# A change to a kernel

A Trainium2 kernel in raw Bass. Each change is traced through the code before it is run; then its result is given, and at the end why.

## The inputs

From the reference program:

~~~python
kernel_name = 'mk_prb_d4_jaxref_r8_4963f0'
~~~

The reference program's inputs, by name, type and shape:

~~~text
L0_attn_hidden_states: float32 [2, 2048, 128]
L0_attn_in_proj_w: float32 [128, 512]
L0_attn_conv_w: float32 [256, 4]
L0_attn_conv_b: float32 [256]
L0_attn_x_proj_w: float32 [256, 96]
L0_attn_dt_proj_w: float32 [64, 256]
L0_attn_dt_proj_b: float32 [256]
L0_attn_dt_ln_w: float32 [64]
L0_attn_b_ln_w: float32 [16]
L0_attn_c_ln_w: float32 [16]
L0_attn_A_log: float32 [256, 16]
L0_attn_D_skip: float32 [256]
L0_attn_out_proj_w: float32 [256, 128]
L0_attn_input_ln_w: float32 [128]
L0_attn_pre_moe_ln_w: float32 [128]
L0_attn_gate_w: float32 [128, 512]
L0_attn_up_w: float32 [128, 512]
L0_attn_down_w: float32 [512, 128]
L0_ffn_gate_w: float32 [32, 128]
L0_ffn_expert_gate: float32 [32, 64, 128]
L0_ffn_expert_up: float32 [32, 64, 128]
L0_ffn_expert_down: float32 [32, 128, 64]
L0_ffn_shared_gate_w: float32 [64, 128]
L0_ffn_shared_up_w: float32 [64, 128]
L0_ffn_shared_down_w: float32 [128, 64]
L1_attn_attention_mask: int32 [4, 512]
L1_attn_Wk: float32 [128, 128]
L1_attn_bk: float32 [128]
L1_attn_Wka: float32 [128, 128]
L1_attn_bka: float32 [128]
L1_attn_Wv: float32 [128, 128]
L1_attn_bv: float32 [128]
L1_attn_gamma: float32 [128]
L1_attn_beta: float32 [128]
L1_ffn_router_w: float32 [128, 4]
L1_ffn_router_b: float32 [4]
L1_ffn_load_balancer: float32 [4]
L1_ffn_sw_w1: float32 [128, 512]
L1_ffn_sw_w3: float32 [128, 512]
L1_ffn_sw_w2: float32 [512, 128]
L1_ffn_me_eq_w: float32 [128, 128]
L1_ffn_me_eq_b: float32 [128]
L1_ffn_me_wv: float32 [128, 128]
L1_ffn_me_bv: float32 [128]
L1_ffn_me_wo: float32 [128, 128]
L1_ffn_me_bo: float32 [128]
L1_ffn_me_c1w: float32 [128, 256]
L1_ffn_me_c1b: float32 [256]
L1_ffn_me_c2w: float32 [256, 128]
L1_ffn_me_c2b: float32 [128]
L1_ffn_ce_syn_w: float32 [128, 128]
L1_ffn_ce_syn_b: float32 [128]
L1_ffn_ce_wv: float32 [128, 128]
L1_ffn_ce_bv: float32 [128]
L1_ffn_ce_wo: float32 [128, 128]
L1_ffn_ce_bo: float32 [128]
L1_ffn_ce_n1g: float32 [128]
L1_ffn_ce_n1b: float32 [128]
L1_ffn_ce_f1w: float32 [128, 256]
L1_ffn_ce_f1b: float32 [256]
L1_ffn_ce_f2w: float32 [256, 128]
L1_ffn_ce_f2b: float32 [128]
L1_ffn_ce_n2g: float32 [128]
L1_ffn_ce_n2b: float32 [128]
L1_ffn_ce_gen_w: float32 [128, 128]
L1_ffn_ce_gen_b: float32 [128]
L1_ffn_ml_w1: float32 [128, 512]
L1_ffn_ml_b1: float32 [512]
L1_ffn_ml_w2: float32 [512, 128]
L1_ffn_ml_b2: float32 [128]
L2_attn_qkv_w: float32 [384, 128]
L2_attn_proj_w: float32 [128, 128]
L2_attn_proj_b: float32 [128]
L2_attn_curvature: float32 [1, 4, 1, 1]
L2_ffn_weight: float32 [128, 128]
L3_attn_Wq: float32 [128, 128]
L3_attn_bq: float32 [128]
L3_attn_Wk: float32 [128, 128]
L3_attn_bk: float32 [128]
L3_attn_Wv: float32 [128, 128]
L3_attn_bv: float32 [128]
L3_attn_Wo: float32 [128, 128]
L3_attn_bo: float32 [128]
L3_ffn_Wq: float32 [128, 512]
L3_ffn_Wkv: float32 [128, 1024]
L3_ffn_Ws: float32 [128, 8]
L3_ffn_Wo: float32 [8, 64, 128]
L3_ffn_bo: float32 [8, 128]
~~~

## The kernel

This version passes the check below. Parts that the changes do not touch are left out, as marked.

~~~python
from contextlib import ExitStack, contextmanager
import numpy as np
import concourse.bass as bass
from concourse import mybir
F32 = mybir.dt.float32
BF16 = mybir.dt.bfloat16
ALU = mybir.AluOpType
ACT = mybir.ActivationFunctionType
AX = mybir.AxisListType
B, S, D = 2, 2048, 128
T = B * S
CH = 512
NC = T // CH
CPB = S // CH
# ... lines 15 to 19 left out
        self.at, n = {}, 0
# ... lines 21 to 56 left out
class Scope:
# ... lines 58 to 70 left out
    def sb(self, name, shape, dt=F32):
        return self.stack.enter_context(self.nc.sbuf_tensor(f"{self.name}_{name}", shape, dt))
    def ps(self, name, shape, dt=F32):
        return self.stack.enter_context(self.nc.psum_tensor(f"{self.name}_{name}", shape, dt))
    def sem(self, name):
        self.sems.append(self.nc.alloc_semaphore(f"{self.name}_{name}"))
        return self.sems[-1]
def wait(eng, sem, value, alone=None):
    eng.wait_ge(sem, value)
    if alone is not None:
        eng.sem_inc(alone, 1)
class Steps:
    def __init__(self, eng, sem):
        self.eng, self.sem, self.base, self.k = eng, sem, 0, 0
# ... lines 85 to 90 left out
        base = self.base + self.k
# ... lines 92 to 95 left out
        self.base, self.k = base + n * per, 0
def load(nc, name, pairs):
    with Scope(nc, name) as sc:
        loaded = sc.sem("loaded")
        with nc.Block() as block:
            @block.sync
            def _(sp):
                for dst, src in pairs:
                    sp.dma_start(dst, src).then_inc(loaded, 16)
                sp.wait_ge(loaded, 16 * len(pairs))
# ... lines 106 to 111 left out
        ps = sc.ps("ps", [128, NC * CH])
# ... lines 113 to 115 left out
        act_waits, dve_waits = sc.sem("act_waits"), sc.sem("dve_waits")
# ... lines 117 to 119 left out
            def _(pe):
                if center:
                    with pe.Fori(0, NC) as c:
                        pe.matmul(cols(ps[0:mean_w.shape[1], :], c), mean_w, cols(src, c), start=True, stop=True).then_inc(mean_ready, 1)
                with pe.Fori(0, NC) as c:
                    wait(pe, squared, c + 1)
                    pe.matmul(cols(ps[0:mean_w.shape[1], :], c), mean_w, cols(sq, c), start=True, stop=True).then_inc(var_ready, 1)
# ... lines 127 to 157 left out
        ps = sc.ps("ps", [128, NC * CH])
        ready, act_done, dve_done = sc.sem("ready"), sc.sem("act_done"), sc.sem("dve_done")
        counts = {"act": 0, "dve": 0}
        before = []
# ... lines 162 to 167 left out
        def place(job, b, k):
            pad = job.get("pad", 0)
            return job["dst"][:, bass.ds(b * (S + pad) + k * CH + pad, CH)]
# ... lines 171 to 213 left out
def expert_blocks(nc, name, src, blocks, weights, dst, resid, bias=None):
# ... lines 215 to 219 left out
        w_ps, o_ps = sc.ps("w_ps", [128, 2, CH]), sc.ps("o_ps", [128, CH])
        g_sb, h_sb = sc.sb("g_sb", [128, 2, CH]), sc.sb("h_sb", [128, 2, CH])
        gate_ready, factors_ready = sc.sem("gate_ready"), sc.sem("factors_ready")
        act_done, hid_done, own = sc.sem("act_done"), sc.sem("hid_done"), sc.sem("dve_step")
        down_done, out_free, pe_waits = sc.sem("down_done"), sc.sem("out_free"), sc.sem("pe_waits")
# ... lines 225 to 278 left out
    pad, RING = K_CONV - 1, 8
    with Scope(nc, "inconv") as sc:
        ps = sc.ps("ps", [128, RING, CH])
        made, copied, conv_step, conv_done, silu_done = (sc.sem(n) for n in ("made", "copied", "conv_step", "conv_done", "silu_done"))
        def place(c, shift):
            return slice((c // CPB) * (S + pad) + (c % CPB) * CH + shift, (c // CPB) * (S + pad) + (c % CPB) * CH + shift + CH)
# ... lines 285 to 331 left out
        own, added = sc.sem("dve_step"), sc.sem("added")
# ... lines 333 to 435 left out
        g_ps, u_ps, w_ps, o_ps = (sc.ps(n, [128, CH]) for n in ("g_ps", "u_ps", "w_ps", "o_ps"))
# ... lines 437 to 442 left out
        pool_waits, dve_waits, act_waits = (sc.sem(n) for n in ("pool_waits", "dve_waits", "act_waits"))
# ... lines 444 to 523 left out
                def emit(g):
                    for n in range(NE):
                        decays(g, n)
                        if known(g, n, 1):
                            sigmoid(*at(g, n, 1))
# ... lines 529 to 536 left out
                def weigh(g, n):
                    lasting(c_copied, blk(g, n) + 2)
                    for k in range(2):
                        lasting(scanned, u(g, n, k) + 3)
                        lasting(hc_used, u(g, n, k) + 1)
                        pool.tensor_tensor(hC[:, k, :], h[:, k, :], c_sb[:, :], ALU.mult).then_inc(hc_ready, 1)
# ... lines 543 to 545 left out
                def emit(g):
                    for n in range(NE):
                        weigh(g, n)
                        if known(g, n, 1):
                            silu(*at(g, n, 1))
# ... lines 551 to 574 left out
                def keep(g, n, k):
                    wait(dve, scanned, u(g, n, k) + 3)
                    dve.tensor_copy(carry[:, n + k * D_STATE:n + k * D_STATE + 1], h[:, k, CH - 1:CH]).then_inc(carried, 1)
# ... lines 578 to 640 left out
def build(nc, io):
    Scope.ended = []
    with ExitStack() as top:
        def keep(name, shape, dt=F32):
            return top.enter_context(nc.sbuf_tensor(name, shape, dt))
# ... lines 646 to 693 left out
        mm = pe.matmul(ps[:, t * n:(t + 1) * n], src[:, t * 128:(t + 1) * 128], w, start=True, stop=True)
    return mm
def top_mask(dve, steps, score, sel, k, e, tri, gt, eq, rank):
    other = score.unsqueeze(2).to_broadcast([128, NT, e, e])
# ... lines 698 to 709 left out
        ps = sc.ps("ps", [128, T], BF16)
        own, parts_done, turned, copied = sc.sem("dve_step"), sc.sem("parts_done"), sc.sem("turned"), sc.sem("copied")
# ... lines 712 to 726 left out
            def _(pe):
                pe.wait_ge(parts_done, 1)
                for q in range(NT // per):
                    for t in range(q * per, (q + 1) * per):
                        mm = pe.transpose(ps[0:3 * e, t * 128:(t + 1) * 128], parts[:, t, :], ident_b)
                    mm.then_inc(turned, 1)
# ... lines 733 to 735 left out
        score, work = sc.sb("score", [128, NT, NE0]), sc.sb("work", [128, NT, NE0])
# ... lines 737 to 739 left out
        ps = sc.ps("ps", [128, NT * NE0])
        own, logits_ready, scored = sc.sem("dve_step"), sc.sem("logits_ready"), sc.sem("scored")
        maxed = sc.sem("maxed")
        with nc.Block() as block:
            @block.tensor
            def _(pe):
                router_logits(pe, ps, src, router, NE0).then_inc(logits_ready, 1)
            @block.scalar
            def _(act):
                act.wait_ge(logits_ready, 1)
                act.activation(score[:, :, :].rearrange("p t e -> p (t e)"), ps[:, :], ACT.Sigmoid).then_inc(scored, 1)
# ... lines 751 to 775 left out
        at = p.at["router"][0]
# ... lines 777 to 783 left out
        own, weighted, act_steps = sc.sem("dve_step"), sc.sem("weighted"), sc.sem("act_step")
# ... lines 785 to 816 left out
        top, total = sc.sb("top", [128, NT, 1]), sc.sb("total", [128, NT, 1])
        ps, b_ps = sc.ps("ps", [128, NT * NE1]), sc.ps("b_ps", [128, len(biases), NE1])
        b_sb = sc.sb("b_sb", [128, len(biases), NE1])
        biases_ready = sc.sem("biases_ready")
        own, logits_ready, shifted, exped = sc.sem("dve_step"), sc.sem("logits_ready"), sc.sem("shifted"), sc.sem("exped")
        with nc.Block() as block:
            @block.tensor
            def _(pe):
                for k, b in enumerate(biases):
                    mm = pe.matmul(b_ps[:, k, :], ones_row, b, start=True, stop=True)
                mm.then_inc(biases_ready, 1)
                router_logits(pe, ps, src, router, NE1).then_inc(logits_ready, 1)
            @block.scalar
            def _(act):
                act.wait_ge(shifted, 1)
                act.activation(ex[:, :, :], rank[:, :, :], ACT.Exp).then_inc(exped, 1)
# ... lines 833 to 854 left out
        w_ps, o_ps = sc.ps("w_ps", [128, 2, n, CH]), sc.ps("o_ps", [128, 2, CH])
        o_sb = sc.sb("o_sb", [128, 2, CH])
        spread, out_ready, out_copied = sc.sem("spread"), sc.sem("out_ready"), sc.sem("out_copied")
        own, done = sc.sem("dve_step"), sc.sem("done")
# ... lines 859 to 870 left out
            def _(act):
                for c in range(NC):
                    act.wait_ge(out_ready, c + 1)
                    if c >= 2:
                        act.wait_ge(done, c - 1)
                    act.activation(o_sb[:, c % 2, :], o_ps[:, c % 2, :], ACT.Identity, bias=bias).then_inc(out_copied, 1)
# ... lines 877 to 899 left out
        ps = sc.ps("ps", [128, 8, CH])
# ... lines 901 to 945 left out
HEADS, HD = 16, 8
N_DOT, N_HYP = 6, 4
ST = S // 128
# ... lines 949 to 952 left out
        ps = sc.ps("ps", [128, NT * n])
        made, copied = sc.sem("made"), sc.sem("copied")
        with nc.Block() as block:
            @block.tensor
            def _(pe):
                for t in range(NT):
                    mm = pe.matmul(ps[:, t * n:(t + 1) * n], src[:, t * 128:(t + 1) * 128], w, start=True, stop=True)
                    if t % per == per - 1:
                        mm.then_inc(made, 1)
            @block.scalar
            def _(act):
                for q in range(NT // per):
                    act.wait_ge(made, q + 1)
                    act.activation(dst[:, q * per:(q + 1) * per, :],
                                   ps[:, q * CH:(q + 1) * CH].rearrange("p (t n) -> p t n", n=n), ACT.Copy).then_inc(copied, 1)
# ... lines 968 to 977 left out
        turned, sq = sc.sb("turned", [128, 2, CH]), sc.sb("sq", [128, 2, CH])
# ... lines 979 to 990 left out
                def project(n):
                    j, c = steps_of[n]
                    if n >= 2:
                        pe.wait_ge(rotated, n - 1)
                    pe.matmul(a_ps[:, n % 2, :], jobs[j]["w"], cols(xn, c), start=True, stop=True)
                    pe.matmul(t_ps[:, n % 2, :], jobs[j]["ws"], cols(xn, c), start=True, stop=True).then_inc(projected, 1)
# ... lines 997 to 1093 left out
        turned_sb = sc.sb("turned", [128, 3, 2, 128], BF16)
        ps = sc.ps("ps", [128, 3, 2, 128], BF16)
        own, split, turned, copied, stored = (sc.sem(k) for k in ("dve_step", "split", "turned_", "copied", "stored"))
# ... lines 1097 to 1111 left out
            def _(pe):
                pe.wait_ge(split, 1)
                for q in range(3):
                    for k, (o, w) in enumerate(pieces):
                        mm = pe.transpose(ps[0:w, q, k, :], parts[:, q, o:o + w], ident_b)
                    mm.then_inc(turned, 1)
            @block.sync
            def _(sp):
                sp.wait_ge(copied, len(pieces))
                for q in range(3):
                    for k, (o, w) in enumerate(pieces):
                        sp.dma_start(dram[q, o:o + w, :], turned_sb[0:w, q, k, :]).then_inc(stored, 16)
                sp.wait_ge(stored, 48 * len(pieces))
Q_STACK, K_STACK = (0, 0, 0, 1, 1, 2), (0, 1, 2, 0, 1, 0)
NP = len(Q_STACK)
def load_stacks(sp, q_dst, k_dst, qd, kd, head, b, sem, rows=HD, at=0):
# ... lines 1128 to 1133 left out
def causal_pass(nc, name, loads, rows, pairs, head0, values, o_dram, z_dram, mask_b, ident_b, chain=None):
    nh = 2 * len(STEPS)
    SP_RING, P_RING = 3, 4
# ... lines 1137 to 1139 left out
        P = sc.sb("P", [128, P_RING, 2, CH])
        o_sb = sc.sb("o_sb", [128, S])
        s_ps, o_ps = sc.ps("s_ps", [128, SP_RING, 2, CH]), sc.ps("o_ps", [128, CH])
        loaded, v_ready = [sc.sem(f"loaded{hp}") for hp in range(pairs)], sc.sem("v_ready")
        scored, exped, summed = sc.sem("scored"), sc.sem("exped"), sc.sem("summed")
        o_copied, o_stored, pool_step = sc.sem("o_copied"), sc.sem("o_stored"), sc.sem("pool_step")
        alone, sp_waits = sc.sem("pool_waits"), sc.sem("sp_waits")
# ... lines 1147 to 1240 left out
def paired_pass(nc, name, loads, rows, pairs, head0, values, o_dram, z_dram, mask_b, ident_b, ext):
    nh = 2 * len(STEPS)
    SP_RING, P_RING, M_RING, PER_N = 2, 4, 3, 2
# ... lines 1244 to 1252 left out
        P = sc.sb("P", [128, P_RING, 2, CH])
        o_sb = sc.sb("o_sb", [128, 2, S])
        mu = sc.sb("mu", [128, 2, ST, CPB])
        s_ps, m_ps, o_ps = sc.ps("s_ps", [128, SP_RING, 2, CH]), sc.ps("m_ps", [128, M_RING, CH]), sc.ps("o_ps", [128, CH])
        loaded, m_loaded = [sc.sem("loaded0"), sc.sem("loaded1")], [sc.sem("m_loaded0"), sc.sem("m_loaded1")]
        v_ready, filled, cleared = sc.sem("v_ready"), sc.sem("filled"), sc.sem("cleared")
        scored, exped, summed = sc.sem("scored"), sc.sem("exped"), sc.sem("summed")
        m_scored, reduced, kept = sc.sem("m_scored"), sc.sem("reduced"), sc.sem("kept")
        o_copied, o_stored = sc.sem("o_copied"), [sc.sem("o_stored0"), sc.sem("o_stored1")]
        n_dma, m_dma = [0], [0]
        def half(c, n=64):
            return slice(64 * c, 64 * c + n)
# ... lines 1265 to 1521 left out
                def shift(n):
                    qc, _, lo = STEPS[n // 2]
                    half = n % 2
                    dve.wait_ge(logged, hp * nh + (n + 1))
                    dve.tensor_tensor(u[:, n % 4, :, lo:], u[:, n % 4, :, lo:], mb[:, qc, 2 * half:2 * half + 2, lo:],
                                      ALU.subtract).then_inc(shifted, 1)
# ... lines 1528 to 1567 left out
                def score(hp, n):
                    lo = STEPS[n // 2][2]
                    at = u[:, n % 4, :, lo:]
                    act.wait_ge(scaled, hp * nh + (n + 1))
                    steps(act.activation(at, at, ACT.Ln))
                    act.activation(at, at, ACT.Exp, scale=-1.0).then_inc(logged, 1)
# ... lines 1574 to 1591 left out
NH3, DH3, TOP3 = 8, 64, 3
def column_softmax_sums(nc, qd, kd, r_dram, xn, side_weights, side_dram):
    NHD, G, RING, E_RING, LAG = B * 16, 8, 3, 12, 11
    HALF = S // 2
    rows = NP * HD
    FIRST, LOOP = 2, 6
    N_LOOP = (NHD - FIRST) // LOOP
    with Scope(nc, "cs") as sc:
        q, k = sc.sb("q", [128, 2, S], BF16), sc.sb("k", [128, 2, S], BF16)
        E = sc.sb("E", [128, E_RING, 2, HALF])
        neg, z = sc.sb("neg", [128, 2, G, 2]), sc.sb("z", [128, 2, G, 2])
# ... lines 1603 to 1606 left out
        s_ps, r_ps, side_ps = sc.ps("s_ps", [128, RING, HALF]), sc.ps("r_ps", [128, CH]), sc.ps("side_ps", [128, CH])
# ... lines 1608 to 1610 left out
        SIDE_AT = {at + n: (kind, ((0,), (1,), (2, 3))[n]) for kind, at in enumerate((3, 7, 11)) for n in range(3)}
        loaded, r_stored = [sc.sem("loaded0"), sc.sem("loaded1")], [sc.sem("r_stored0"), sc.sem("r_stored1")]
        scored, maxed, exped = sc.sem("scored"), sc.sem("maxed"), sc.sem("exped")
        gap_ready, gap_exped, w_ready = sc.sem("gap_ready"), sc.sem("gap_exped"), sc.sem("w_ready")
        summed, r_copied, own, cleared = sc.sem("summed"), sc.sem("r_copied"), sc.sem("pool_step"), sc.sem("cleared")
# ... lines 1616 to 1618 left out
        class Segment:
# ... lines 1620 to 1627 left out
            def slot(self, t, ring, per_tile=1):
# ... lines 1629 to 1633 left out
        with nc.Block() as block:
            @block.sync
            def _(sp):
                def get(it, p):
                    head = it * 2 + p
# ... lines 1639 to 1672 left out
            def _(pe):
                def score(seg, t, h):
# ... lines 1675 to 1678 left out
                    for c in range(2):
                        half = slice(64 * c, 64 * c + 64)
# ... lines 1681 to 1695 left out
                def side(seg, e, kind, quarters):
# ... lines 1697 to 1702 left out
                    for j in quarters:
                        part = slice(j * 128, (j + 1) * 128)
# ... lines 1705 to 1708 left out
                def emit(seg):
# ... lines 1710 to 1717 left out
                last = Segment(N_LOOP - 1, LOOP)
# ... lines 1719 to 1721 left out
            def _(act):
                def emit(seg):
                    for t in seg.tiles():
# ... lines 1725 to 1732 left out
                        if t % ST in SIDE_AT and SIDE_AT[t % ST][1][-1] == 3:
                            kind, e = SIDE_AT[t % ST][0], t // ST
# ... lines 1735 to 1743 left out
            def _(pool):
# ... lines 1745 to 1754 left out
                def join(seg, n):
# ... lines 1756 to 1769 left out
                def emit(seg):
# ... lines 1771 to 1780 left out
            def _(dve):
# ... lines 1782 to 1796 left out
                def emit(seg):
                    for t in seg.tiles():
                        for h in range(2):
                            u, j, g = 2 * t + h, t % G, (t // G) % 2
                            dve.wait_ge(scored, seg.count(2 * ST, u + 1))
                            dve.tensor_reduce(neg[:, g, j, h:h + 1], s_ps[:, seg.slot(u, RING, 2), :], AX.X, ALU.max,
                                              negate=True).then_inc(maxed, 1)
# ... lines 1804 to 1813 left out
                last = Segment(N_LOOP - 1, LOOP)
                invert(last, LOOP * ST // G - 1)
                collect(last, LOOP - 1)
def embed_attention(nc, x, xn, C, W, io, qf, kf, vf):
    with Scope(nc, "l3a") as sc:
        qd = nc.dram_tensor("q3_parts", (3, 128, T), BF16).ap()
        kd = nc.dram_tensor("k3_parts", (3, 128, T), BF16).ap()
        r_dram = nc.dram_tensor("r3", (NT, S), F32).ap()
# ... lines 1822 to 1833 left out
        spread = r_dram.rearrange("e (c t) -> c e t", c=16)
# ... lines 1835 to 1838 left out
def route_top3(nc, src, router, tri, s):
    with Scope(nc, "route3") as sc:
        sel, rank = sc.sb("sel", [128, NT, NH3]), sc.sb("rank", [128, NT, NH3])
        gt, eq = (sc.sb(n, [128, NT, NH3, NH3]) for n in ("gt", "eq"))
        ps = sc.ps("ps", [128, NT * NH3])
        own, logits_ready, scored = sc.sem("dve_step"), sc.sem("logits_ready"), sc.sem("scored")
        with nc.Block() as block:
            @block.tensor
            def _(pe):
                router_logits(pe, ps, src, router, NH3).then_inc(logits_ready, 1)
            @block.scalar
            def _(act):
                act.wait_ge(logits_ready, 1)
                act.activation(s.rearrange("p t e -> p (t e)"), ps[:, :], ACT.Sigmoid).then_inc(scored, 1)
            @block.vector
            def _(dve):
                steps = Steps(dve, own)
                dve.wait_ge(scored, 1)
                top_mask(dve, steps, s, sel[:, :, :], TOP3, NH3, tri, gt[:, :, :, :], eq[:, :, :, :], rank[:, :, :])
                steps(dve.tensor_tensor(s, s, sel[:, :, :], ALU.mult))
def start_output(nc, x, s, bo, ident, acc):
    with Scope(nc, "start") as sc:
        sT = sc.sb("sT", [NH3, 2, 4, 128])
        s_ps, a_ps = sc.ps("s_ps", [128, 2, CH]), sc.ps("a_ps", [128, 2, 4, 128])
        turned, turned_sb, added = sc.sem("turned"), sc.sem("turned_sb"), sc.sem("added")
        copied = [sc.sem("copied0"), sc.sem("copied1")]
        with nc.Block() as block:
            @block.tensor
            def _(pe):
                def turn(q):
                    if q >= 2:
                        pe.wait_ge(turned_sb, q - 1)
                    for t in range(4):
                        mm = pe.transpose(s_ps[0:NH3, q % 2, t * 128:(t + 1) * 128], s[:, 4 * q + t, :], ident)
                    mm.then_inc(turned, 1)
                turn(0)
                for q in range(NT // 4):
                    if q + 1 < NT // 4:
                        turn(q + 1)
                    if q >= 2:
                        pe.wait_ge(copied[q % 2], q // 2)
                    pe.wait_ge(turned_sb, q + 1)
                    for t in range(4):
                        tile = 4 * q + t
                        pe.matmul(a_ps[:, q % 2, t, :], x[:, tile * 128:(tile + 1) * 128], ident, start=True, stop=False)
                        mm = pe.matmul(a_ps[:, q % 2, t, :], sT[:, q % 2, t, :], bo, start=False, stop=True)
                    mm.then_inc(added, 1)
            @block.vector
            def _(dve):
                for q in range(NT // 4):
                    dve.wait_ge(turned, q + 1)
                    if q >= 2:
                        dve.wait_ge(added, q - 1)
                    dve.tensor_copy(sT[:, q % 2, :, :].rearrange("p t n -> p (t n)"), s_ps[0:NH3, q % 2, :]).then_inc(turned_sb, 1)
            @block.scalar
            def _(act):
                for q in range(NT // 4):
# ... lines 1896 to 1944 stand in the diff
                def get(it, p):
                    at = bass.ds(it * DH3, DH3)
                    for c in range(2):
                        for dst, src in ((q, qd), (k, kd)):
                            sp.dma_start(dst[half(c), p, :], src[at, p * S:(p + 1) * S]).then_inc(loaded[p], 16)
                    sp.dma_start(v[:, p, :, :].rearrange("p t d -> p (t d)"),
                                 vd[bass.ds(it, 1), :, p * ST * DH3:(p + 1) * ST * DH3].rearrange("h p n -> (h p) n")).then_inc(loaded[p], 16)
                get(0, 0)
                get(0, 1)
                with sp.Fori(0, NH3 - 1) as it:
                    for p in range(2):
                        wait(sp, weighed, it * N + (p + 1) * (N // 2), sp_waits)
# ... lines 1957 to 2068 stand in the diff
                        if u == 1:
                            if not (first and quad == 0):
                                wait(pool, zs_ready, it * QUADS + quad, pool_waits)
                            pool.tensor_tensor(psum[:, :, :], P[:, (g - 1) % RING, :, :], P[:, g % RING, :, :], ALU.add).then_inc(pooled, 2)
                        else:
                            wait(pool, pooled, it * N + g, pool_waits)
                            pool.tensor_tensor(psum[:, :, :], psum[:, :, :], P[:, g % RING, :, :], ALU.add).then_inc(pooled, 1)
                        if u == UNITS - 1:
                            if not (first and quad < 2):
                                pool.wait_ge(z_ready, it * QUADS + (quad - 1))
                            wait(pool, pooled, it * N + (g + 1), pool_waits)
                            pool.tensor_tensor(zs[:, quad % 2, :], psum[:, 0, :], psum[:, 1, :], ALU.add).then_inc(zs_ready, 1)
                heads(pool, emit)
# ... lines 2082 to 2152 stand in the diff
        parts = sc.sb("parts", [128, 2, 3, T], BF16)
        rest = sc.sb("rest", [128, 4, CH])
        ps = sc.ps("ps", [128, 4, CH])
        made, high, rested, mid, low = (sc.sem(n) for n in ("made", "high", "rested", "mid", "low"))
        stored = [sc.sem("stored0"), sc.sem("stored1")]
        steps = [(j, c) for j in range(len(jobs)) for c in range(NC)]
        with nc.Block() as block:
            @block.tensor
            def _(pe):
                for n, (j, c) in enumerate(steps):
                    if n >= 4:
                        pe.wait_ge(rested, n - 3)
                    pe.matmul(ps[:, n % 4, :], jobs[j][0], cols(xn, c), start=True, stop=True).then_inc(made, 1)
            @block.scalar
            def _(act):
                def middle(n):
                    j, c = steps[n]
                    act.wait_ge(rested, n + 1)
                    act.activation(parts[:, j % 2, 1, c * CH:(c + 1) * CH], rest[:, n % 4, :], ACT.Copy).then_inc(mid, 1)
                for n, (j, c) in enumerate(steps):
                    if c == 0 and j >= 2:
                        act.wait_ge(stored[j % 2], n_stores * (j // 2))
                    act.wait_ge(made, n + 1)
                    act.activation(parts[:, j % 2, 0, c * CH:(c + 1) * CH], ps[:, n % 4, :],
                                   ACT.Copy if jobs[j][2] is None else ACT.Identity, scale=jobs[j][1],
                                   **({} if jobs[j][2] is None else dict(bias=jobs[j][2]))).then_inc(high, 1)
# ... lines 2179 to 2182 left out
            def _(dve):
                def last(n):
                    j, c = steps[n]
                    dve.wait_ge(mid, n + 1)
                    at = slice(c * CH, (c + 1) * CH)
                    dve.tensor_tensor(parts[:, j % 2, 2, at], rest[:, n % 4, :], parts[:, j % 2, 1, at], ALU.subtract).then_inc(low, 1)
                for n, (j, c) in enumerate(steps):
# ... lines 2190 to 2196 left out
                    if n >= 2:
                        last(n - 2)
# ... lines 2199 to 2220 left out
            def _(sp):
                for dst, src in pairs:
                    sp.dma_start(dst, src).then_inc(stored, 16)
                sp.wait_ge(stored, 16 * len(pairs))
# ... lines 2225 to 2229 left out
            def _(dve):
                for n, other in enumerate(others):
                    if n:
                        dve.wait_ge(added, n)
                    dve.tensor_tensor(dst[:, :], dst[:, :], other, ALU.add).then_inc(added, 1)
def mamba(nc, x, xn, C, io, wT):
    pm, pf = PACKS["m"], PACKS["f"]
    with Scope(nc, "mamba") as sc:
        pad = K_CONV - 1
        xs, zs = sc.sb("xs", [128, 2, T]), sc.sb("zs", [128, 2, T])
# ... lines 2240 to 2276 left out
def layouts(i):
# ... lines 2278 to 2313 left out
    head = np.arange(128) // HD
# ... lines 2315 to 2329 left out
    l3 = dict(a3, FWq=i["L3_ffn_Wq"], FWk=i["L3_ffn_Wkv"][:, :512], FWv=i["L3_ffn_Wkv"][:, 512:], Ws=i["L3_ffn_Ws"],
              wo2=np.concatenate([wo, wo], axis=1).transpose(1, 0, 2), bo3=i["L3_ffn_bo"])
# ... lines 2332 to 2354 left out
    for row, block, columns in ones:
# ... lines 2356 to 2369 left out
~~~

## The check

Each version is built for the chip and then run in the instruction-level simulator with its race detector on. The run must end, and the outputs must be finite and agree with the reference within bounds. A version can fail by a data race, a semaphore race, a deadlock, NaN or inf, wrong values, a read of memory that it has not written, or a refusal by the build. The simulator fills memory that was never written with NaN and refuses most reads of bytes that still belong to an earlier tile.

## Change 1, to the kernel above

~~~diff
--- before.py
+++ after.py
@@ -1896,49 +1896,51 @@
                     act.wait_ge(added, q + 1)
                     act.activation(acc[:, 4 * q:4 * q + 4, :], a_ps[:, q % 2, :, :], ACT.Copy).then_inc(copied[q % 2], 1)
 def dense_attention(nc, qd, kd, vd, s, wo2, ident, acc):
-    QUADS, UNITS, AHEAD, NEXT, RING, SLOTS = 2 * CPB, 8, 12, 2, 8, 3
-    N = QUADS * UNITS
+    QUADS, UNITS, AHEAD, NEXT, RING, SLOTS = 2 * CPB, 8, 12, 2, 16, 2
+    N, PER_MAX = QUADS * UNITS, UNITS - 2
     with Scope(nc, "da") as sc:
         q, k = sc.sb("q", [128, 2, S]), sc.sb("k", [128, 2, S])
         v = sc.sb("v", [128, 2, ST, DH3])
         P = sc.sb("P", [128, RING, 2, CH])
-        mx, neg = sc.sb("mx", [128, 2, 4, 2]), sc.sb("neg", [128, 2, 4])
-        lift = sc.sb("lift", [128, 2, CH])
+        run, top = sc.sb("run", [128, 2, 2, CH]), sc.sb("top", [128, 2, CH])
+        neg = sc.sb("neg", [128, 2, 4])
         ones_f = sc.sb("ones_f", [128, 2])
         psum, zs = sc.sb("psum", [128, 2, CH]), sc.sb("zs", [128, 2, CH])
         rz, w = sc.sb("rz", [128, 4]), sc.sb("w", [128, 2, 4])
         o_sb = sc.sb("o_sb", [128, 2, CH])
-        s_ps = sc.ps("s_ps", [128, SLOTS, 2, CH])
+        s_ps, lift = sc.ps("s_ps", [128, SLOTS, 2, CH]), sc.ps("lift", [128, 2, CH])
         o_ps, x_ps = sc.ps("o_ps", [128, CH]), sc.ps("x_ps", [128, CH])
         loaded, cleared = [sc.sem("loaded0"), sc.sem("loaded1")], sc.sem("cleared")
-        neg_ready, spread, lifted = sc.sem("neg_ready"), sc.sem("spread"), sc.sem("lifted")
-        scored, taken, exped, weighed, pooled = sc.sem("scored"), sc.sem("taken"), sc.sem("exped"), sc.sem("weighed"), sc.sem("pooled")
+        scored, copied, maxed, joined = sc.sem("scored"), sc.sem("copied"), sc.sem("maxed"), sc.sem("joined")
+        turned, neg_ready, spread, shifted = sc.sem("turned"), sc.sem("neg_ready"), sc.sem("spread"), sc.sem("shifted")
+        exped, weighed, pooled = sc.sem("exped"), sc.sem("weighed"), sc.sem("pooled")
         zs_ready, z_ready, z_read = sc.sem("zs_ready"), sc.sem("z_ready"), sc.sem("z_read")
         o_copied, y_ready, y_added = sc.sem("o_copied"), sc.sem("y_ready"), sc.sem("y_added")
         own, alone, sp_waits, pool_waits = sc.sem("dve_step"), sc.sem("dve_waits"), sc.sem("sp_waits"), sc.sem("pool_waits")
+        act_waits, pe_waits = sc.sem("act_waits"), sc.sem("pe_waits")
         N_DMA = 5
         def half(c):
             return slice(64 * c, 64 * c + 64)
-        def units(last):
-            every = [[("max", g + AHEAD), ("exp", g + NEXT), ("exp", g + NEXT + 1), ("max", g + AHEAD + 1)] for g in range(0, N, 2)]
-            return [[u for u in step if u[1] < N or not last] for step in every]
-        START = [("max", g) for g in range(AHEAD)] + [("exp", g) for g in range(NEXT)]
-        PER = sum(len(step) for step in units(False))
-        def made_by(it, last, unit):
-            place = {u: n for n, u in enumerate(u for step in units(last) for u in step)}
-            if unit in place:
-                return it * PER + (len(START) + place[unit] + 1)
-            if isinstance(it, int) and it == 0:
-                return START.index(unit) + 1
-            early = sum(units(False), []).index((unit[0], unit[1] + N))
-            return it * PER + (len(START) + early - PER + 1)
+        def reach(eng, sem, value, alone=None):
+            if not isinstance(value, int) or value > 0:
+                wait(eng, sem, value, alone)
+        def unit(it, g):
+            return it * N + g
+        def place(g):
+            return g % N // (N // 2), g % N // UNITS, g % UNITS
+        def quad_of(it, g):
+            return it * QUADS + g // UNITS
+        def maxima_before(it, g):
+            return quad_of(it, g) * PER_MAX + max(g % UNITS - 1, 0)
         def heads(eng, emit):
-            emit(0, True, False)
+            emit(0, range(-AHEAD, N, 2), N * NH3)
             with eng.Fori(1, NH3 - 1) as it:
-                emit(it, False, False)
-            emit(NH3 - 1, False, True)
-        def before(it, quad):
-            return (it, quad - 1) if quad else (it - 1, QUADS - 1)
+                emit(it, range(0, N, 2), N * NH3)
+            emit(NH3 - 1, range(0, N, 2), N)
+        def scored_in(g, limit):
+            return [x for x in (g + AHEAD, g + AHEAD + 1) if x < limit]
+        def exped_in(g, limit):
+            return [x for x in (g + NEXT, g + NEXT + 1) if 0 <= x < limit]
         with nc.Block() as block:
             @block.sync
             def _(sp):
@@ -1957,112 +1959,107 @@
                         get(it + 1, p)
             @block.tensor
             def _(pe):
-                def scores(it, n, kind, g, slot):
-                    it, g = (it, g) if g < N else (it + 1, g - N)
-                    p, quad = g // (N // 2), g // UNITS
-                    if kind == "max" and g % (N // 2) == 0:
-                        pe.wait_ge(loaded[p], (it + 1) * (16 * N_DMA))
-                    if not (isinstance(n, int) and n < SLOTS):
-                        pe.wait_ge(taken, n - (SLOTS - 1))
+                def score(it, g):
+                    p, quad, u = place(g)
+                    if g % (N // 2) == 0:
+                        pe.wait_ge(loaded[p], (it + g // N + 1) * (16 * N_DMA))
+                    reach(pe, copied, unit(it, g - SLOTS + 1))
+                    reach(pe, maxed, maxima_before(it, g - SLOTS))
                     for c in range(2):
-                        if kind == "max":
-                            tile, part = (quad % CPB) * 4 + g % UNITS // 2, 2 * (g % 2) + c
-                            mm = pe.matmul(s_ps[:, slot, c, :], q[half(c), p, tile * 128:(tile + 1) * 128],
-                                           k[half(c), p, part * CH:(part + 1) * CH], start=True, stop=True)
-                        else:
-                            kt = 2 * (g % UNITS) + c
-                            mm = pe.matmul(s_ps[:, slot, c, :], k[half(c), p, kt * 128:(kt + 1) * 128],
-                                           q[half(c), p, (quad % CPB) * CH:(quad % CPB + 1) * CH], start=True, stop=True)
+                        kt = 2 * u + c
+                        mm = pe.matmul(s_ps[:, g % SLOTS, c, :], k[half(c), p, kt * 128:(kt + 1) * 128],
+                                       q[half(c), p, (quad % CPB) * CH:(quad % CPB + 1) * CH], start=True, stop=True)
                     mm.then_inc(scored, 1)
                 def weigh(it, g):
-                    p, quad, u = g // (N // 2), g // UNITS, g % UNITS
-                    pe.wait_ge(exped, it * N + (g + 1))
-                    if u == 0 and not (isinstance(it, int) and it * QUADS + quad == 0):
-                        pe.wait_ge(o_copied, it * QUADS + quad)
+                    p, quad, u = place(g)
+                    pe.wait_ge(exped, unit(it, g + 1))
+                    if u == 0:
+                        reach(pe, o_copied, quad_of(it, g))
                     for c in range(2):
                         mm = pe.matmul(o_ps[half(c), :], v[:, p, 2 * u + c, :], P[:, g % RING, c, :], start=(u == 0), stop=(u == UNITS - 1))
                     mm.then_inc(weighed, 1)
-                def spread_maxima(it, quad):
-                    pe.wait_ge(neg_ready, it * QUADS + (quad + 1))
-                    if not (isinstance(it, int) and it * QUADS + quad < 2):
-                        pe.wait_ge(y_added, it * QUADS + (quad - 1))
+                def turn(it, g):
+                    n = quad_of(it, g)
+                    pe.wait_ge(joined, n + 1)
+                    reach(pe, shifted, (n - 1) * UNITS)
                     for t in range(4):
-                        mm = pe.transpose(x_ps[:, t * 128:(t + 1) * 128], neg[:, quad % 2, t:t + 1].to_broadcast([128, 128]), ident)
+                        at = slice(t * 128, (t + 1) * 128)
+                        mm = pe.transpose(lift[:, g // UNITS % 2, at], top[:, g // UNITS % 2, at], ident)
+                    mm.then_inc(turned, 1)
+                def spread_maxima(it, g):
+                    pe.wait_ge(neg_ready, quad_of(it, g) + 1)
+                    for t in range(4):
+                        mm = pe.transpose(lift[:, g // UNITS % 2, t * 128:(t + 1) * 128],
+                                          neg[:, g // UNITS % 2, t:t + 1].to_broadcast([128, 128]), ident)
                     mm.then_inc(spread, 1)
-                def z_sums(it, quad, last=False):
-                    if last:
-                        pe.wait_ge(y_added, it * QUADS + quad)
-                    else:
-                        pe.wait_ge(lifted, it * QUADS + (quad + 2))
-                    pe.wait_ge(zs_ready, it * QUADS + (quad + 1))
+                def z_sums(it, g):
+                    n = quad_of(it, g)
+                    reach(pe, y_added, n)
+                    pe.wait_ge(zs_ready, n + 1)
                     for t in range(4):
-                        mm = pe.matmul(x_ps[:, 2 * t:2 * t + 2], zs[:, quad % 2, t * 128:(t + 1) * 128], ones_f[:, :], start=True, stop=True)
+                        mm = pe.matmul(x_ps[:, 2 * t:2 * t + 2], zs[:, g // UNITS % 2, t * 128:(t + 1) * 128], ones_f[:, :], start=True, stop=True)
                     mm.then_inc(z_ready, 1)
-                def project(it, quad):
-                    pe.wait_ge(z_read, it * QUADS + (quad + 1))
-                    pe.wait_ge(o_copied, it * QUADS + (quad + 1))
+                def project(it, g):
+                    n = quad_of(it, g)
+                    pe.wait_ge(z_read, n + 1)
+                    pe.wait_ge(o_copied, n + 1)
                     for t in range(4):
-                        mm = pe.matmul(x_ps[:, t * 128:(t + 1) * 128], o_sb[:, quad % 2, t * 128:(t + 1) * 128],
-                                       wo2[:, bass.ds(it * 128, 128)], start=True, stop=True)
+                        mm = pe.matmul(x_ps[:, t * 128:(t + 1) * 128], o_sb[:, g // UNITS % 2, t * 128:(t + 1) * 128],
+                                       wo2[:, bass.ds((it + g // N) * 128, 128)], start=True, stop=True)
                     mm.then_inc(y_ready, 1)
-                def emit(it, first, last):
-                    if first:
-                        pe.wait_ge(cleared, 1)
-                        for n, (kind, g) in enumerate(START):
-                            if (kind, g) == ("exp", 0):
-                                spread_maxima(it, 0)
-                            scores(it, n, kind, g, n % SLOTS)
-                    n = 0
-                    for g, step in zip(range(0, N, 2), units(last)):
-                        quad, u = g // UNITS, g % UNITS
-                        lag = not (first and quad == 0)
-                        for kind, unit in step:
-                            late = 1 if n < 2 else 0
-                            scores(it, it * PER + (len(START) + n + late), kind, unit, n % SLOTS)
-                            n += 1
-                        weigh(it, g)
-                        weigh(it, g + 1)
-                        if u == 0 and lag:
-                            z_sums(*before(it, quad))
-                        if u == 2 and lag:
-                            project(*before(it, quad))
-                        if u == 4 and not (last and quad == QUADS - 1):
-                            spread_maxima(*((it, quad + 1) if quad + 1 < QUADS else (it + 1, 0)))
-                    if last:
-                        z_sums(it, QUADS - 1, True)
-                        project(it, QUADS - 1)
+                def emit(it, steps, limit):
+                    for g in steps:
+                        u = g % UNITS
+                        first = isinstance(it, int) and it == 0
+                        if u == 4 and g >= -4 and g - 2 + AHEAD < limit:
+                            turn(it, g - 4 + UNITS)
+                        for x in scored_in(g, limit):
+                            score(it, x)
+                        if g >= 0:
+                            weigh(it, g)
+                            weigh(it, g + 1)
+                        if u == 0 and (g > 0 or not first and g == 0):
+                            z_sums(it, g - UNITS)
+                        if u == 2 and (g > 2 or not first and g == 2):
+                            project(it, g - 2 - UNITS)
+                        if u == 4 and g >= -4 and g - 2 + AHEAD < limit:
+                            spread_maxima(it, g - 4 + UNITS)
+                pe.wait_ge(cleared, 1)
                 heads(pe, emit)
+                z_sums(NH3 - 1, N - UNITS)
+                project(NH3 - 1, N - UNITS)
             @block.scalar
             def _(act):
-                def exp(it, last, g):
-                    act.wait_ge(taken, made_by(it, last, ("exp", g)))
+                def keep(it, g):
+                    act.wait_ge(scored, unit(it, g + 1))
+                    reach(act, weighed, unit(it, g - RING + 1))
+                    reach(act, pooled, unit(it, g - RING + 1))
+                    act.activation(P[:, g % RING, :, :], s_ps[:, g % SLOTS, :, :], ACT.Copy).then_inc(copied, 1)
+                def exp(it, g):
+                    act.wait_ge(shifted, unit(it, g + 1))
                     act.activation(P[:, g % RING, :, :], P[:, g % RING, :, :], ACT.Exp).then_inc(exped, 1)
-                def copy_lift(it, quad):
-                    act.wait_ge(spread, it * QUADS + (quad + 1))
-                    act.activation(lift[:, quad % 2, :], x_ps[:, :], ACT.Copy).then_inc(lifted, 1)
-                def copy_o(it, quad):
-                    act.wait_ge(weighed, it * N + (quad + 1) * UNITS)
-                    if not (isinstance(it, int) and it * QUADS + quad < 2):
-                        act.wait_ge(y_ready, it * QUADS + (quad - 1))
-                    act.activation(o_sb[:, quad % 2, :], o_ps[:, :], ACT.Copy).then_inc(o_copied, 1)
-                def emit(it, first, last):
-                    if first:
-                        copy_lift(it, 0)
+                def copy_o(it, g):
+                    n = quad_of(it, g)
+                    act.wait_ge(weighed, unit(it, g + UNITS))
+                    reach(act, y_ready, n - 1)
+                    act.activation(o_sb[:, g // UNITS % 2, :], o_ps[:, :], ACT.Copy).then_inc(o_copied, 1)
+                def emit(it, steps, limit):
+                    for g in steps:
+                        first = isinstance(it, int) and it == 0
+                        for x in scored_in(g, limit):
+                            keep(it, x)
+                        if g % UNITS == 0 and (g > 0 or not first and g == 0):
+                            copy_o(it, g - UNITS)
+                        for x in exped_in(g, limit):
+                            exp(it, x)
+                heads(act, emit)
+                copy_o(NH3 - 1, N - UNITS)
+            @block.gpsimd
+            def _(pool):
+                def emit(it, steps, limit):
                     for g in range(N):
                         quad, u = g // UNITS, g % UNITS
-                        exp(it, last, g)
-                        if u == 1 and not (first and quad == 0):
-                            copy_o(*before(it, quad))
-                        if u == 7 and not (last and quad == QUADS - 1):
-                            copy_lift(*((it, quad + 1) if quad + 1 < QUADS else (it + 1, 0)))
-                    if last:
-                        copy_o(it, QUADS - 1)
-                heads(act, emit)
-            @block.gpsimd
-            def _(pool):
-                def emit(it, first, last):
-                    for g in range(N):
-                        quad, u = g // UNITS, g % UNITS
+                        first = isinstance(it, int) and it == 0
                         if u == 0:
                             continue
                         pool.wait_ge(exped, it * N + (g + 1))
@@ -2082,71 +2079,78 @@
             @block.vector
             def _(dve):
                 dve.memset(ones_f[:, :], 1.0).then_inc(cleared, 1)
-                steps = Steps(dve, own)
-                PER_QUAD = 1
-                def maxima(it, g, made, slot):
-                    dve.wait_ge(scored, made)
-                    dve.tensor_reduce(mx[:, g // UNITS % 2, g % UNITS // 2, g % 2:g % 2 + 1], s_ps[:, slot, :, :].rearrange("p c n -> p (c n)"),
-                                      AX.X, ALU.max, negate=True).then_inc(taken, 1)
-                def join(it, quad, made):
-                    wait(dve, taken, made, alone)
-                    if not (isinstance(it, int) and it * QUADS + quad < 2):
-                        dve.wait_ge(spread, it * QUADS + (quad - 1))
-                    dve.tensor_reduce(neg[:, quad % 2, :], mx[:, quad % 2, :, :], AX.X, ALU.min).then_inc(neg_ready, 1)
-                def shift(it, g, made, slot):
-                    quad = g // UNITS
-                    dve.wait_ge(scored, made)
+                steps_done = Steps(dve, own)
+                def maxima(it, g):
+                    u = g % UNITS
+                    if u < 2:
+                        return
+                    dve.wait_ge(scored, unit(it, g + 1))
+                    if u < 4:
+                        wait(dve, copied, unit(it, g - 1))
+                        other = P[:, (g - 2) % RING, :, :]
+                    else:
+                        wait(dve, maxed, quad_of(it, g) * PER_MAX + (u - 3))
+                        other = run[:, u % 2, :, :]
+                    dve.tensor_tensor(run[:, u % 2, :, :], s_ps[:, g % SLOTS, :, :], other, ALU.max).then_inc(maxed, 1)
+                def join(it, g):
+                    n = quad_of(it, g)
+                    wait(dve, maxed, n * PER_MAX + PER_MAX)
+                    steps_done(dve.tensor_tensor(run[:, 0, :, :], run[:, 0, :, :], run[:, 1, :, :], ALU.max))
+                    reach(dve, turned, n - 1)
+                    dve.tensor_tensor(top[:, g // UNITS % 2, :], run[:, 0, 0, :], run[:, 0, 1, :], ALU.max).then_inc(joined, 1)
+                def negate(it, g):
+                    n = quad_of(it, g)
+                    dve.wait_ge(turned, n + 1)
+                    reach(dve, spread, n - 1)
+                    dve.tensor_reduce(neg[:, g // UNITS % 2, :], lift[:, g // UNITS % 2, :].rearrange("p (t k) -> p t k", t=4),
+                                      AX.X, ALU.max, negate=True).then_inc(neg_ready, 1)
+                def shift(it, g):
                     if g % UNITS == 0:
-                        dve.wait_ge(lifted, it * QUADS + (quad + 1))
-                    if not (isinstance(it, int) and it * N + g < RING):
-                        dve.wait_ge(weighed, it * N + (g - RING + 1))
-                        dve.wait_ge(pooled, it * N + (g - RING + 1))
-                    dve.tensor_tensor(P[:, g % RING, :, :], s_ps[:, slot, :, :], lift[:, quad % 2, :].unsqueeze(1).to_broadcast([128, 2, CH]),
-                                      ALU.add).then_inc(taken, 1)
-                def weights(it, quad):
-                    dve.wait_ge(z_ready, it * QUADS + (quad + 1))
+                        dve.wait_ge(spread, quad_of(it, g) + 1)
+                    at = P[:, g % RING, :, :]
+                    dve.wait_ge(copied, unit(it, g + 1))
+                    dve.tensor_tensor(at, at, lift[:, g // UNITS % 2, :].unsqueeze(1).to_broadcast([128, 2, CH]), ALU.add).then_inc(shifted, 1)
+                def weights(it, g):
+                    n, quad = quad_of(it, g), g // UNITS % QUADS
+                    head = it + g // N
+                    dve.wait_ge(z_ready, n + 1)
                     dve.reciprocal(rz[:, :], x_ps[:, 0:8:2]).then_inc(z_read, 1)
-                    wait(dve, z_read, it * QUADS + (quad + 1), alone)
-                    p, first_tile = quad // CPB, (quad // CPB) * ST + (quad % CPB) * 4
-                    steps(dve.tensor_tensor(w[:, quad % 2, :].unsqueeze(2), rz[:, :].unsqueeze(2),
-                                            s[:, first_tile:first_tile + 4, bass.ds(it, 1)], ALU.mult))
-                def add(it, quad):
-                    dve.wait_ge(y_ready, it * QUADS + (quad + 1))
+                    wait(dve, z_read, n + 1, alone)
+                    tile = (quad // CPB) * ST + (quad % CPB) * 4
+                    steps_done(dve.tensor_tensor(w[:, quad % 2, :].unsqueeze(2), rz[:, :].unsqueeze(2),
+                                                 s[:, tile:tile + 4, bass.ds(head, 1)], ALU.mult))
+                def add(it, g):
+                    quad = g // UNITS % QUADS
+                    dve.wait_ge(y_ready, quad_of(it, g) + 1)
                     first_tile = (quad // CPB) * ST + (quad % CPB) * 4
                     for t in range(4):
                         tile = acc[:, first_tile + t, :]
                         ins = dve.scalar_tensor_tensor(out=tile, in0=x_ps[:, t * 128:(t + 1) * 128], scalar=w[:, quad % 2, t:t + 1], in1=tile,
                                                        op0=ALU.mult, op1=ALU.add)
                     ins.then_inc(y_added, 1)
-                def take(it, kind, g, made, slot):
-                    it, g = (it, g) if g < N else (it + 1, g - N)
-                    if kind == "max":
-                        maxima(it, g, made, slot)
-                        if g % UNITS == UNITS - 1:
-                            join(it, g // UNITS, made)
-                    else:
-                        shift(it, g, made, slot)
-                def emit(it, first, last):
-                    if first:
-                        for n, (kind, g) in enumerate(START):
-                            take(it, kind, g, n + 1, n % SLOTS)
-                    n = 0
-                    for g, step in zip(range(0, N, 2), units(last)):
-                        quad, u = g // UNITS, g % UNITS
-                        if u == 2 and not (first and quad == 0):
-                            weights(*before(it, quad))
-                        if u == 4 and not (first and quad == 0):
-                            add(*before(it, quad))
-                        for kind, unit in step:
-                            take(it, kind, unit, it * PER + (len(START) + n + 1), n % SLOTS)
-                            n += 1
-                    if last:
-                        weights(it, QUADS - 1)
-                        add(it, QUADS - 1)
-                def counted(it, first, last):
-                    steps.base, steps.k = (0, 0) if first else (it * (PER_QUAD * QUADS) - 1, 0)
-                    emit(it, first, last)
-                heads(dve, counted)
+                PER_HEAD = 2 * QUADS
+                def emit(it, steps, limit):
+                    first = isinstance(it, int) and it == 0
+                    if not first:
+                        steps_done.base, steps_done.k = it * PER_HEAD, 0
+                    for g in steps:
+                        u = g % UNITS
+                        lag = g >= UNITS or not first
+                        for x in scored_in(g, limit):
+                            maxima(it, x)
+                        if u == 2 and g + AHEAD < limit:
+                            join(it, g + AHEAD - 6)
+                        if u == 2 and g > 0 and lag:
+                            weights(it, g - 2 - UNITS)
+                        if u == 4 and g >= -4 and g - 2 + AHEAD < limit:
+                            negate(it, g - 4 + UNITS)
+                        if u == 4 and g > 0 and lag:
+                            add(it, g - 4 - UNITS)
+                        for x in exped_in(g, limit):
+                            shift(it, x)
+                heads(dve, emit)
+                weights(NH3 - 1, N - UNITS)
+                add(NH3 - 1, N - UNITS)
 def project_parts(nc, name, xn, jobs):
     n_stores = 16 * len(jobs[0][3])
     with Scope(nc, name) as sc:
~~~

### Trace

1. The diff in order.
   - Constants: RING 8→16, SLOTS 3→2, new PER_MAX = 6, N = 64, QUADS = 8.
   - Buffers: `mx` and the SBUF `lift` go; `run` [128,2,2,CH], `top` [128,2,CH] and a PSUM `lift` [128,2,CH] come.
   - Semaphores: `taken` and `lifted` go; `copied`, `maxed`, `joined`, `turned`, `shifted`, `act_waits`, `pe_waits` come.
   - Helpers: `heads` now passes `range(-12, 64, 2)` first, then `range(0, 64, 2)`, with limit N*NH3, and N for the last head.
   - PE: one `score` per unit, plus `turn` and `spread_maxima` into `lift`.
   - ACT: `keep` copies scores to P, then `exp`, `copy_o`.
   - Pool: only the signature and `first`.
   - DVE: `maxima`, `join`, `negate`, `shift`, `weights`, `add`.

2. Space. PSUM: s_ps takes 4 banks, lift 2, o_ps 1, x_ps 1, which is 8 of 8. SBUF per partition: P grows from 32 to 64 KiB, run adds 8 KiB, top 4 KiB, and SBUF lift frees 4 KiB, a growth near 40 KiB. In this scope q and k are 32 KiB, v 8, P 64, run 8, top 4, psum 4, zs 4, o_sb 4: about 128 KiB. Outside it are x or xn, acc and weights, 16 KiB each where fp32 [128, T]. Even with three of those and wo2 (4 KiB) the sum is about 180 KiB, under about 208 KiB. The outer allocations are left out, so the total cannot be formed exactly.

3. First trips. Steps begin at g = -12. `scored_in(-12)` gives 0, 1; g = -2 gives 10, 11. `exped_in` gives 0, 1 at g = -2. For g = -12, u is 4, and `g >= -4` excludes turn. For g = -4, u = 4 and g-2+12 = 6 is below the limit: turn(0, 0), quad 0. DVE `join` at u == 2: g = -6 has u = 2, so join(0, 0). It follows maxima of 6 and 7, scored at g = -6. g = -14 is not in the range. Join for quad 0 happens once. PE at g = -4 then turns it, scores 8 and 9, and spreads.

4. Last head. limit = 64, join at u == 2 with g+12 < 64: g = 2, 10, ..., 50; g = 50 gives join(56), quad 7. g = 2 gives join(8), quad 1. Turn: g = 4 has g+10 < 64, turn(8); g = 52 has 62 < 64, turn(56); g = 60 has 70, excluded. Negate agrees. In a middle head g = 58 gives join(64), next head quad 0, and g = 60 gives turn(64). The counts match.

5. Slot reuse of s_ps. score(g) waits `copied` ≥ g-1, so unit g-2 is copied. Its maximum needs `maxima_before(it, g-2)`. For g-2 with u = 7 this is quad*6+6, all six. For u = 2 it is 1, and for u = 0 or 1 it is 0 in the quad, where no maximum reads s_ps. At negative arguments `g % N // UNITS` is not used: `quad_of(0, -2)` is -1, value -6+5, skipped by `reach`. In a loop head g is at least 12. This closes.

6. Do maxima and keep read one PSUM bank together? `keep` reads s_ps slot g % 2 on ACT after `scored` ≥ g+1. For u ≥ 2 `maxima` on DVE reads the same slot after the same `scored` value. For u = 2 or 3 it waits `copied` ≥ g-1, which covers unit g-2 and not unit g. For u ≥ 4 it waits only on `maxed`. Nothing orders ACT's read of unit g against DVE's. The Trainium skill's PSUM page states that two different engines on one bank and quadrant raise PSUM_COLLISION, reads against reads included. Unit 2 makes this concrete: `scored` reaches 3, ACT reads slot 0 and DVE reads slot 0. DVE's wait `copied` ≥ 1 is long met. The reads overlap on the chip.

7. Is that counted by the check? The task's data race is two accesses that nothing orders, a bank conflict among them. The earlier code had DVE alone reading s_ps and ACT alone reading o_ps; x_ps was read by both but under chained waits. So the passing code gives no example of two unordered readers, and the question stays open until the remaining accesses are traced.

8. `lift` banks. lift[quad % 2] is one bank. PE `turn` for quad n waits `shifted` ≥ (n-1)*8, so all shifts of quad n-2 have read it. `negate` waits `turned` ≥ n+1. `spread_maxima` waits `neg_ready` ≥ n+1. `shift` of the first unit waits `spread` ≥ n+1. Closed. The turns are fp32 transposes of `top` with the identity. `negate` reduces over k, per query in partitions, and the spread broadcasts it back over partitions; the sign is negative and `shift` adds it.

9. P ring and DVE reads. `keep` on unit g waits `weighed` and `pooled` ≥ g-15, so unit g-16 is used. `maxima` for u = 2, 3 reads P of g-2, copied by ACT; `shift` later writes it in place on DVE. The write of unit 0 comes after the maxima in DVE order, and `joined`, `turned` and `spread` chain it. Pool's u == 1 reads P[(g-1) % 16] and P[g % 16], with `pooled` raised by 2 then 1, eight per quad. Unit (g-1) was exped earlier, before unit g. Closed.

10. `run` reuse. Maxima u = 2 of quad n+1 writes run[0] while join's two ops of quad n may still read it. At g = -4 DVE runs maxima 8, 9 (u = 0, 1, nothing); at g = -2, maxima 10 writes run[0]. Between them, `negate(0)` waits `turned` ≥ 1, which needs `joined` ≥ 1, so join's final read is complete. Closed. Maxima u = 4 waits `maxed` quad*6+1, which is u = 2's increment; u = 7 waits 4, u = 5's. Join waits 6. Own step counting: join and weights each use one, 16 per head; head 0 has join for quads 0..8, nine, and weights for 0..6, seven, total 16 = PER_HEAD. Closed.

11. Deadlock. At g = 0 PE scores 12, 13, needing `copied` ≥ 12 and maxima up to 11. ACT at g = -2 keeps 10, 11, then exp 0, 1, needing `shifted`, which needs `spread`, issued by PE at g = -4. DVE at g = -2 does maxima 10, 11 before shift. At g = 2, ACT keeps 14 and 15; at g = 4 it keeps 16, needing `weighed` ≥ 1 and `pooled` ≥ 1. PE weighed 0 at g = 0; Pool raises `pooled` by 2 after exp 1. At g = 6, keep 19 needs `pooled` ≥ 4, from exp 3, done at g = 0. PE at g = 8 does z_sums(0), needing `zs_ready` 1 after exp 7, done by ACT at g = 4. copy_o(0) at ACT g = 8 needs `weighed` 8, from PE g = 6. It comes after keep 20, 21, which need PE's scores at g = 8, issued before weigh. PE weigh 8 waits `o_copied` 1, supplied by copy_o. No cycle.

12. `x_ps`: z_sums waits `y_added` ≥ n, project waits `z_read`, weights waits `z_ready`, add waits `y_ready`. Ordered. `neg` reuse waits `spread` ≥ n-1. `top` reuse waits `turned` ≥ n-1. The order of the `o_sb` reuse is on `y_ready` n-1.

13. Weighing. All counts, slots and values close. The one access left unordered is step 6: ACT `keep` and DVE `maxima` reading the same s_ps banks from the same `scored` value, on every unit with u ≥ 2. It happens on essentially every schedule, and the Trainium skill treats simultaneous reads as a collision. The forecast is a data race in the form of a PSUM bank conflict, tempered only by whether the detector flags reads against reads.

Verdict before the run: it fails with a data race (chance of passing: 35 in 100).

### Result

The version failed with a data race.

~~~text
PsumBankConflict: PSUM bank conflict (core 0): DVE READ(da_s_ps) and the earlier Activation READ(da_s_ps) both use PSUM bank 0, partitions 0-31, and nothing orders them: the earlier instruction is Activation instruction #4291 and engine DVE is only synchronized with Activation instructions through #4289.
Prior Instruction I-31508 : ACT Activation wait:S[da_scored]>=3 out=[dt.float32@da_P_set+2048:[[16384, 128], [1, 1024]]] in=[dt.float32@da_s_ps_set:[[2048, 128], [1, 1024]], 0, 1, 0] func=ActivationFunctionType.Copy  update:S[da_copied]++1
Current Instruction I-33786 : DVE TensorTensor wait:S[da_copied]>=1 out=[dt.float32@da_run_set:[[2048, 128], [1, 1024]]] in=[dt.float32@da_s_ps_set:[[2048, 128], [1, 1024]], dt.float32@da_P_set:[[16384, 128], [1, 1024]]] op=AluOpType.max  update:S[da_maxed]++1
~~~

## Trying a fix

Step 6 found it. Activation #4291 is `keep` of unit 2, `da_scored`>=3; the DVE TensorTensor is its `maxima`, held only by `da_copied`>=1, which reaches #4289. A repair must order the two readers; waiting in `maxima` for unit g's copy covers every u >= 2.

~~~diff
--- before.py
+++ after.py
@@ -2085,5 +2085,5 @@
                     if u < 2:
                         return
-                    dve.wait_ge(scored, unit(it, g + 1))
+                    dve.wait_ge(copied, unit(it, g + 1))
                     if u < 4:
                         wait(dve, copied, unit(it, g - 1))
~~~

`copied` at g+1 implies `scored` at g+1 through ACT, so the score is written and ACT's read is over. The next `keep` on that slot follows a PE write that waits on `maxed`. The new risk is a cycle: at step g, `keep` of g+13 needs `weighed` and `pooled` g-2, supplied by earlier steps, and precedes the step's `exp` calls. No space or count changes. A hidden fault elsewhere in the loops remains the main doubt. Chance of passing: 81 in 100.

The patched version passed the check.

The run confirms the cure: `maxima` now follows the copy of its own unit; the patched version was not run on a chip. The try's "held only by `da_copied`>=1" is inexact: DVE also waits for `scored` >= 3, which orders it behind PE's scores of unit 2 but not behind ACT's copy of them. The patch gives up the overlap of a unit's copy and maximum, which both read the same banks and so may not run unordered. The later `copied` wait for u < 4 is now redundant.

## Why change 1 failed

The deciding rule, from the PSUM page of the Trainium skill, is that two engines on one bank and quadrant must be ordered, reads against reads included. Before the change DVE alone read `s_ps`. A chip would be exposed too: the skill measured ScalarE-read with VectorE-read raising PSUM_COLLISION, with readers mostly getting wrong data. This kernel on a chip: not run.

The trace in hindsight. The forecast was right, and step 6 decided it. The doubt of steps 7 and 13, whether the detector flags reads against reads, is settled: it does. Recounted and holding: the `copied` wait of step 5, the eight PSUM banks and the SBUF growth of step 2, and the joins of steps 4 and 10 with `PER_HEAD` = 16. Step 2 rested partly on left-out outer allocations. Step 6's "The reads overlap on the chip" was not run; the code shows only that they may. Step 13's "on essentially every schedule" goes too far in the same way: what holds on every schedule is that no wait orders the reads. The trace named no second fault, and the patched version showed none in the check.

To carry over. When a change gives a PSUM tile a second reader on another engine, check that a wait orders the two reads of the same bank and quadrant; a shared wait on the producer's semaphore does not, even though neither access writes.
